# A change to a kernel

A Trainium2 kernel in raw Bass. Each change is traced through the code before it is run; then its result is given, and at the end why.

## The inputs

From the reference program:

~~~python
kernel_name = 'mk_vit_tower_d1_tok_img1024_r4_1ee65d'
~~~

The reference program's inputs, by name, type and shape:

~~~text
x: float32 [16, 3, 96, 96]
L0_tok_W: float32 [768, 256]
L0_tok_b: float32 [256]
L0_tok_cls_token: float32 [1, 1, 256]
L0_tok_pos_embedding: float32 [1, 37, 256]
L0_tok_gamma: float32 [256]
L0_tok_beta: float32 [256]
L0_attn_Wq: float32 [256, 256]
L0_attn_Wkv_short: float32 [256, 512]
L0_attn_Wkv_long: float32 [256, 512]
L0_attn_Wo: float32 [256, 256]
L0_attn_mix_weight: float32 []
L0_attn_decay_factor: float32 []
L0_ffn_expert_sel: float32 [32, 256]
L0_ffn_keys: float32 [32, 256, 128]
L0_ffn_values: float32 [32, 128, 256]
~~~

## The kernel

This version passes the check below. Parts that the changes do not touch are left out, as marked.

~~~python
from contextlib import ExitStack
import concourse.bass as bass
from concourse import mybir
F32 = mybir.dt.float32
F32R = mybir.dt.float32r
BF16 = mybir.dt.bfloat16
ALU = mybir.AluOpType
ACT = mybir.ActivationFunctionType
AX = mybir.AxisListType
P = 128
EPS = 1e-5
HEADS = 16
TOP = 4
Q, KS, VS, KL, VL, WO = range(6)
def vit_tower(nc, x, tok_w, tok_b, cls_token, pos, gamma, beta, wq, wkv_short, wkv_long, wo,
              mix_weight, decay_factor, expert_sel, keys, values, out):
    B, C, IMG, _ = x.shape
    PATCH = 16
    G = IMG // PATCH
    N = G * G + 1
    T = B * N
    D = tok_w.shape[1]
    DK = D // P
# ... lines 24 to 26 left out
    HD = D // HEADS
# ... lines 28 to 32 left out
    TILES = [(t, min(P, T - t)) for t in range(0, T, P)]
    NT = len(TILES)
    LAST = TILES[-1][1]
# ... lines 36 to 38 left out
    with ExitStack() as ctx:
        def sb(name, shape, dt=F32, to=ctx):
            return to.enter_context(nc.sbuf_tensor(name, shape, dt))
        def sem(name):
            return ctx.enter_context(nc.semaphore(name))
# ... lines 44 to 46 left out
        parity = sb("parity", [P, 2])
# ... lines 48 to 52 left out
        gam = sb("gam", [P, D])
        bet = sb("bet", [P, D])
        sel_t = [sb(f"sel_t_{p}", [P, DK, P], F32R) for p in ("hi", "lo")]
        h1 = sb("h1", [P, NT, D])
        xn = sb("xn", [P, 2, D])
        stats = sb("stats", [P, 6])
        mv = sb("mv", [P, 3, NT, 2])
        veps = sb("veps", [P, 3, NT])
        rstd = sb("rstd", [P, 3, NT])
        xt = [sb(f"xt_{p}", [P, DK, T], F32R) for p in ("hi", "lo")]
        w_raw = sb("w_raw", [P, DK, 6, D])
# ... lines 64 to 72 left out
        wt_raw = sb("wt_raw", [P, KT, D], to=early)
        wt = [sb(f"wt_{p}", [P, KT, D], F32R, to=early) for p in ("hi", "lo")]
        pick = sb("pick", [N, B, N], F32R, to=early)
        pos_b = sb("pos_b", [N, D], to=early)
        pos_split = [sb(f"pos_{p}", [N, D], F32R, to=early) for p in ("hi", "lo")]
        first_rows = sb("first_rows", [N, D], to=early)
        bias_rows = sb("bias_rows", [N, D], to=early)
        sel_raw = sb("sel_raw", [E, D], to=early)
        hg = sb("hg", [P, D], to=early)
# ... lines 82 to 84 left out
        v_sb = sb("v_sb", [P, 2, 2, D])
# ... lines 86 to 89 left out
        probs_n = sb("probs_n", [P, 2, NT * N2])
        row_max = sb("row_max", [P, 2 * NT])
        row_sum = sb("row_sum", [P, 2 * NT])
# ... lines 93 to 99 stand in the diff
        gate_e = sb("gate_e", [E, T])
        gate_t = sb("gate_t", [E, T])
        gate_x = sb("gate_x", [P, NT, E])
# ... lines 103 to 110 left out
        ps = ctx.enter_context(nc.psum_tensor("ps", [P, 8, 512], F32))
        v_dram = nc.dram_tensor("v_rows", [T, 2, D], F32, kind="Internal").ap()
        g_dram = nc.dram_tensor("gate_rows", [E, T], F32, kind="Internal").ap()
        x_landed = [sem(f"x_landed{c}") for c in range(C)]
        wt_landed = sem("wt_landed")
        pos_landed, cls_landed, bias_landed, gb_landed, sel_landed, scal_landed = (
            sem(s) for s in ("pos_landed", "cls_landed", "bias_landed", "gb_landed", "sel_landed", "scal_landed"))
        w_landed = [sem(f"w_landed{n}") for n in range(4)]
        k_landed = [sem(f"k_landed{i}") for i in range(RING)]
        v_landed = [sem(f"v_landed{i}") for i in range(RING)]
        g_landed = [sem(f"g_landed{i}") for i in range(RING)]
        x_sorted2 = sem("x_sorted2")
        x_sorted, zeros_done = sem("x_sorted"), sem("zeros_done")
        const_done = sem("const_done")
        pool_step = sem("pool_step")
        dve_step = sem("dve_step")
        wt_hi, wt_lo = sem("wt_hi"), sem("wt_lo")
        sel_turned, sel_hi, sel_lo = sem("sel_turned"), sem("sel_hi"), sem("sel_lo")
        patch_turned, patch_hi, patch_lo = sem("patch_turned"), sem("patch_hi"), sem("patch_lo")
        pos_ready = sem("pos_ready")
        bias_ready, mix_exp, mix_ready, parity_ready = sem("bias_ready"), sem("mix_exp"), sem("mix_ready"), sem("parity_ready")
        tok_done = sem("tok_done")
# ... lines 133 to 139 stand in the diff
        v_loaded = [sem("v_loaded0"), sem("v_loaded1")]
        k_copied, q_masked = sem("k_copied"), sem("q_masked")
# ... lines 142 to 149 stand in the diff
        logit_done, gate_exp, gate_top, gate_back, gate_out, gate_stored = (
            sem(s) for s in ("logit_done", "gate_exp", "gate_top", "gate_back",
                             "gate_out", "gate_stored"))
        k_split, v_split = sem("k_split"), sem("v_split")
        ek_hi, ev_hi = sem("ek_hi"), sem("ev_hi")
        up_done, relu_done, gated, h_hi, h_lo, down_done = (
            sem(s) for s in ("up_done", "relu_done", "gated", "h_hi", "h_lo", "down_done"))
        tile_done, res_ready = sem("tile_done"), sem("res_ready")
        out_stored = sem("out_stored")
        def f32(ap):
            return ap.bitcast(F32)
# ... lines 161 to 164 left out
        def patch_psum(bank):
            return ps[:, bank, 0:WG * BH].rearrange("p (w b h) -> p w b h", w=WG, b=B)
        st_ps = ps[0:N2, 0:2, 0:HQ]
        pt_ps = ps[:, 4:6, :].rearrange("p a n -> p (a n)")[0:N2, 0:HEADS * N]
# ... lines 169 to 172 left out
        def turned_ps(bank, n):
            return ps[:, bank, 0:DK * P].rearrange("p (k t) -> p k t", k=DK)[:, :, 0:n]
        def images_of(i):
            return min(B, -(-(TILES[i][0] + TILES[i][1]) // N))
        def qk_from_psum(eng, c, j):
            kind, h = j // DK, j % DK
            eng.wait_ge(qk_done, 3 * DK * c + j + 1)
            src = ps[:, 2 + j, 0:HALF]
            if kind == 0:
                nc.scalar.activation(qt[:, h, c * HALF:(c + 1) * HALF], src, ACT.Copy,
                                     scale=float(HD) ** -0.5).then_inc(qk_out_act, 1)
                return
            dst = kt[:, h, c * BHALF:(c + 1) * BHALF, kind - 1, :]
            src = src.rearrange("p (b n) -> p b n", n=N)
            if c == 0:
# ... lines 188 to 193 stand in the diff
            return ps[:, 6 + slot, 0:DK * N2]
        def down_ps(i):
# ... lines 196 to 201 stand in the diff
        X_TURN_AT = {B + 2: (0, 1), B + 3: (2,)}
        PROJECT_BANK = (0, 1, 0, 5, 4)
        block = ctx.enter_context(nc.Block())
        @block.sync
        def _(sp):
            for c in range(C):
                x_c = bass.AP(x.tensor, x.offset + c * IMG * IMG,
                              [[C * IMG * IMG, B], [PATCH * IMG, G], [1, PATCH * IMG]])
                sp.dma_start(x_in[:, c, :], x_c).then_inc(x_landed[c], 16)
            for n, (first, count, src) in enumerate(((Q, 1, wq), (KS, 2, wkv_short), (KL, 2, wkv_long), (WO, 1, wo))):
                sp.dma_start(w_raw[:, :, first:first + count, :].rearrange("p k a n -> p k (a n)"),
                             src.rearrange("(k p) n -> p k n", p=P)).then_inc(w_landed[n], 16)
            for vector, dst in ((gamma, gam), (beta, bet)):
                sp.dma_start(dst[:, :], vector.rearrange("(o d) -> o d", o=1).to_broadcast([P, D])).then_inc(gb_landed, 16)
            sp.dma_start(sel_raw[:, :], expert_sel).then_inc(sel_landed, 16)
            for n, one in enumerate((mix_weight, decay_factor)):
                sp.dma_start(scal[:, n:n + 1], one.rearrange("(o d) -> o d", o=1).to_broadcast([P, 1])).then_inc(scal_landed, 16)
            def load_keys(e, slot):
                sp.dma_start(raw_k[:, slot, :].rearrange("p (k f) -> p k f", k=DK),
                             keys[bass.ds(e, 1)].rearrange("o (k p) f -> p (o k) f", p=P)).then_inc(k_landed[slot], 16)
            def load_values(e, slot):
                sp.dma_start(raw_v[:, slot, :],
                             values[bass.ds(e, 1)].rearrange("o p n -> p (o n)")).then_inc(v_landed[slot], 16)
# ... lines 225 to 232 left out
            for i, (t0, n) in enumerate(TILES):
                sp.wait_ge(v_out[i % 2], i // 2 + 1)
                sp.dma_start(v_dram[t0:t0 + n], v_sb[0:n, i % 2]).then_inc(v_stored[i % 2], 16)
            sp.wait_ge(v_stored[0], 16 * ((NT + 1) // 2))
            sp.wait_ge(v_stored[1], 16 * (NT // 2))
            def load_v(b, slot):
                for n in range(2):
                    sp.dma_start(v_now[n * N:(n + 1) * N, slot, :],
                                 v_dram[bass.ds(b * N, N), n, :]).then_inc(v_loaded[slot], 16)
            load_v(0, 0)
            load_v(1, 1)
            with sp.Fori(2, B - 1, 2) as b:
                for u in range(2):
                    sp.wait_ge(pv_done, b + u - 1)
# ... lines 247 to 276 left out
            for i, (t0, n) in enumerate(TILES):
                sp.wait_ge(res_ready, i + 1)
                sp.dma_start(out[t0:t0 + n, :], h2[0:n, i, :]).then_inc(out_stored, 16)
            sp.wait_ge(out_stored, 16 * NT)
        @block.scalar
        def _(act):
            act.dma_start(pos_b[:, :], pos.rearrange("o n d -> (o n) d")).then_inc(pos_landed, 16)
            act.dma_start(bias_rows[:, :], tok_b.rearrange("(o d) -> o d", o=1).to_broadcast([N, D])).then_inc(bias_landed, 16)
# ... lines 285 to 287 left out
            act.activation(sorted_x(1), unsorted_x(1), ACT.Copy).then_inc(x_sorted2, 1)
            for g in range(2 * KT):
                act.wait_ge(patch_turned, g + 1)
                act.activation(patch_view(pt[0], g // 2, g % 2), patch_psum(g % 3), ACT.Copy).then_inc(patch_hi, 1)
                if g % 4 == 3:
                    c = g // 4
                    act.wait_ge(wt_landed, 16)
# ... lines 295 to 301 stand in the diff
            act.wait_ge(sel_turned, 1)
            act.activation(sel_t[0][:, :, 0:E], ps[:, 2, 0:DK * E].rearrange("p (k e) -> p k e", k=DK), ACT.Copy).then_inc(sel_hi, 1)
            def high_keys(e, low, u):
# ... lines 305 to 307 left out
                act.activation(ek[0][:, u], raw_k[:, u, :].rearrange("p (k f) -> p k f", k=DK), ACT.Copy).then_inc(ek_hi, 1)
            def high_values(e, low, u):
# ... lines 310 to 312 left out
                act.activation(ev[0][:, u], raw_v[:, u], ACT.Copy).then_inc(ev_hi, 1)
# ... lines 314 to 316 left out
            def turned_high(i, bank, turned, done):
                t0, n = TILES[i]
                act.wait_ge(turned, i + 1)
                act.activation(xt[0][:, :, t0:t0 + n], turned_ps(bank, n), ACT.Copy).then_inc(done, 1)
# ... lines 321 to 332 stand in the diff
                if i >= 2:
                    act.wait_ge(v_stored[0], 16 * (i // 2))
                for br in range(2):
                    last = act.activation(v_sb[0:n, 0, br, :], ps[0:n, 6, br * D:(br + 1) * D], ACT.Copy,
# ... lines 337 to 342 stand in the diff
                    act.wait_ge(st_done, b - 1)
                act.activation(k_now[:, slot], kt[:, :, bass.ds(b, 1)].rearrange("p k o n m -> p k (o n m)"),
                               ACT.Copy).then_inc(k_copied, 1)
            def exps(b, slot):
                act.wait_ge(sub_done, b + 1)
                act.activation(probs[:, slot, :], probs[:, slot, :], ACT.Exp).then_inc(exp_done, 1)
            def copy_probs(b, low, slot):
                act.wait_ge(p_turned, b + 1)
# ... lines 351 to 379 stand in the diff
                act.activation(o_split[0][:, :, t0:t0 + n], ot[:, :, t0:t0 + n], ACT.Copy).then_inc(o_hi, 1)
            for s in range(B - 2, B + 5):
                step(s, s, s, s % 2)
                for i in O_SPLIT_AT.get(s, ()):
                    attended_high(i)
                for i in X_TURN_AT.get(s, ()):
# ... lines 386 to 390 left out
            act.activation(gate_t[:, :].rearrange("p (c t) -> p c t", c=2), ps[0:E, 6:8, 0:HALF], ACT.Copy).then_inc(logit_out, 1)
            act.wait_ge(logit_turned, 1)
            act.activation(gate_x[:, 0:NT - 1, :], ps[:, 4, 0:(NT - 1) * E].rearrange("p (i e) -> p i e", e=E), ACT.Exp, scale=-1.0)
            act.activation(gate_x[0:LAST, NT - 1, :], ps[0:LAST, 4, (NT - 1) * E:NT * E], ACT.Exp, scale=-1.0).then_inc(gate_exp, 1)
            def relu(e, low, u):
# ... lines 396 to 398 left out
                act.activation(relu_h[:, u, :].rearrange("p (c t) -> p c t", c=2),
                               ps[:, 2 * (u % 2):2 * (u % 2) + 2, 0:HALF], ACT.Relu).then_inc(relu_done, 1)
            def high_part(e, low, u):
# ... lines 402 to 404 left out
                act.activation(hs[0][:, u, :], hg_f[:, u, :], ACT.Copy).then_inc(h_hi, 1)
# ... lines 406 to 426 left out
        def _(pe):
# ... lines 428 to 448 left out
            def embed(i):
                t0, n = TILES[i]
# ... lines 451 to 453 left out
                mm.then_inc(tok_done, 1)
            def turn_rows(i, bank, seen, slot, done):
                n = TILES[i][1]
                pe.wait_ge(xn_ready, seen)
                for k in range(DK):
                    mm = pe.transpose(ps[:, bank, k * P:k * P + n], xn[0:n, slot, k * P:(k + 1) * P], ident[0:n, 0:n])
                mm.then_inc(done, 1)
            def turn_first(i):
                if i >= 2:
                    pe.wait_ge(xt_lo, i - 1)
                turn_rows(i, i % 2, i + 1, i % 2, xn_turned)
# ... lines 465 to 467 left out
            for i, (t0, n) in enumerate(TILES):
                for p in range(2):
                    pe.matmul(ps[0:n, 3 + i, 0:D], pick[:].rearrange("p b n -> p (b n)")[:, t0:t0 + n],
# ... lines 471 to 477 left out
            for k in range(DK):
                mm = pe.transpose(ps[:, 2, k * E:(k + 1) * E], sel_raw[:, k * P:(k + 1) * P], ident[0:E, 0:E])
# ... lines 480 to 482 left out
            turn_first(0)
            embed(NT - 1)
            for i in range(1, FIRST_HALF_TILES):
                turn_first(i)
            def queries_keys(c, j):
                kind, h = (Q, KS, KL)[j // DK], j % DK
                for k in range(DK):
# ... lines 490 to 509 stand in the diff
                    pe.wait_ge(v_out[i % 2], i // 2)
                for k in range(DK):
# ... lines 512 to 521 stand in the diff
                if low >= 1:
                    pe.wait_ge(st_biased, b)
                for h in range(DK):
                    mm = pe.matmul(st_ps[:, h, :], k_now[:, u, h, :], q_now[:, u, h, :], start=True, stop=True)
                mm.then_inc(st_done, 1)
            def turn_scores(b, low, u):
# ... lines 528 to 530 left out
                for i, (t0, n) in enumerate(TILES):
                    mm = pe.transpose(s_ps(u)[0:n, i * N2:(i + 1) * N2], st_sb[:, u, t0:t0 + n], ident[0:N2, 0:N2])
                mm.then_inc(s_turned, 1)
            def turn_probs(b, low, u):
                pe.wait_ge(p_scaled, b + 1)
                if low >= 1:
                    pe.wait_ge(p_copied, b)
                for i, (t0, n) in enumerate(TILES):
                    mm = pe.transpose(pt_ps[:, t0:t0 + n], probs_n[0:n, u, i * N2:(i + 1) * N2], ident[0:n, 0:n])
                mm.then_inc(p_turned, 1)
            def weigh_values(b, low, u):
# ... lines 542 to 548 stand in the diff
                        mm = pe.matmul(o_ps(u)[32 * j:32 * j + 32, h * N2:(h + 1) * N2], v_now[:, u, 32 * pair:32 * pair + 32],
                                       pt_sb[:, u, pair * N2:(pair + 1) * N2], start=True, stop=True)
                mm.then_inc(pv_done, 1)
            def step(s, low, high, u):
                if low >= 1 and high <= B:
                    turn_scores(s - 1, low - 1, (u + 1) % 2)
                if high < B:
                    scores(s, low, u)
                if low >= 3 and high <= B + 2:
# ... lines 558 to 570 stand in the diff
                if i >= 2:
                    pe.wait_ge(h2_ready, i - 1)
                for k in range(DK):
                    mm = three(ps[0:n, PROJECT_BANK[i], 0:D], [a[:, k, t0:t0 + n] for a in o_split],
                               [a[:, k, WO, :] for a in w], k == 0, k == DK - 1)
                mm.then_inc(wo_done, 1)
            def turn_second(i):
# ... lines 578 to 584 stand in the diff
                    pe.wait_ge(st_biased, B)
                    pe.wait_ge(sub_done, B)
                for i in PROJECT_AT.get(s, ()):
                    project(i)
                for i in X_TURN_AT.get(s, ()):
                    turn_second(i)
            def logits(c):
                for k in range(DK):
                    mm = three(ps[:, 6 + c, 0:HALF], [a[:, k, :] for a in sel_t],
                               [a[:, k, c * HALF:(c + 1) * HALF] for a in xt], k == 0, k == DK - 1)
                return mm
            def up_half(u, c):
                for k in range(DK):
                    mm = three(ps[:, 2 * (u % 2) + c, 0:HALF], [a[:, u, k, :] for a in ek],
                               [a[:, k, c * HALF:(c + 1) * HALF] for a in xt], k == 0, k == DK - 1)
                return mm
            def expert_up(e, low, u):
                pe.wait_ge(k_split, e + 1)
                if low >= 2:
                    pe.wait_ge(relu_done, e - 1)
# ... lines 605 to 611 stand in the diff
            project(NT - 1)
# ... lines 613 to 619 stand in the diff
                pe.wait_ge(h_lo, e + 1)
                pe.wait_ge(v_split, e + 1)
                for i, (t0, n) in enumerate(TILES):
                    mm = three(down_ps(i)[0:n], [a[:, u % 2, t0:t0 + n] for a in hs], [a[:, u, :] for a in ev],
                               False, last, skip_group_check=True)
                    if last:
                        mm.then_inc(tile_done, 1)
                if not last:
                    mm.then_inc(down_done, 1)
            pe.wait_ge(logit_out, 1)
            for i, (t0, n) in enumerate(TILES):
                mm = pe.transpose(ps[0:n, 4, i * E:(i + 1) * E], gate_t[:, t0:t0 + n], ident[0:E, 0:E])
# ... lines 632 to 635 left out
            for i, (t0, n) in enumerate(TILES):
                mm = pe.transpose(ps[:, 6:8, :].rearrange("p a n -> p (a n)")[0:E, t0:t0 + n], gates_top[0:n, i, :], ident[0:n, 0:n])
# ... lines 638 to 641 left out
            for i in range((NT + 1) // 2):
                pe.matmul(ps[:, 4 + i, :], zeros[:, 0:P], zeros[:, :], start=True, stop=False, skip_group_check=True)
# ... lines 644 to 650 left out
        def _(dve):
            count = [0]
            def chain(ins):
                count[0] += 1
                ins.then_inc(dve_step, 1)
                dve.wait_ge(dve_step, count[0])
# ... lines 657 to 659 left out
            for a in pt:
                last = dve.memset(f32(a[:].rearrange("p k (b n) -> p k b n", n=N)[:, :, :, 0]), 0.0)
            last.then_inc(zeros_done, 1)
# ... lines 663 to 670 left out
            dve.tensor_tensor(pos_split[1][:, :], pos_b[:, :], f32(pos_split[0][:, :]), ALU.subtract).then_inc(pos_ready, 1)
            for g in range(2 * KT):
# ... lines 673 to 676 left out
                dve.tensor_tensor(patch_view(pt[1], g // 2, g % 2), patch_psum(g % 3),
                                  f32(patch_view(pt[0], g // 2, g % 2)), ALU.subtract).then_inc(patch_lo, 1)
                if g % 4 == 3:
                    c = g // 4
                    dve.wait_ge(wt_hi, c + 1)
                    dve.tensor_tensor(wt[1][:, 2 * c:2 * c + 2, :], wt_raw[:, 2 * c:2 * c + 2, :],
                                      f32(wt[0][:, 2 * c:2 * c + 2, :]), ALU.subtract).then_inc(wt_lo, 1)
            dve.wait_ge(const_done, 6)
            dve.wait_ge(scal_landed, 32)
            chain(dve.tensor_copy(dist[:, 0, :], dist_i[:, :]))
            chain(dve.tensor_scalar(dist[:, 1, :], dist[:, 0, :], -1.0, None, ALU.mult))
            chain(dve.tensor_tensor(dist[:, 0, :], dist[:, 0, :], dist[:, 1, :], ALU.max))
            chain(dve.tensor_scalar(scal[:, 3:4], scal[:, 1:2], -1.0, 1.0, ALU.mult, ALU.add))
            dve.tensor_scalar(dist[:, 1, :], dist[:, 0, :], -1.0, scal[0:N2, 3:4], ALU.mult, ALU.mult).then_inc(bias_ready, 1)
            dve.wait_ge(mix_exp, 1)
            chain(dve.tensor_scalar(scal[:, 6:7], scal[:, 2:3], 1.0, None, ALU.add))
            chain(dve.reciprocal(scal[:, 4:5], scal[:, 6:7]))
            chain(dve.tensor_scalar(scal[:, 5:6], scal[:, 4:5], -1.0, 1.0, ALU.mult, ALU.add))
            dve.tensor_reduce(parity[:, :], head_mask[:, :].rearrange("p (j t) -> p t j", t=2), AX.X, ALU.add).then_inc(mix_ready, 1)
            dve.wait_ge(gb_landed, 32)
# ... lines 697 to 702 stand in the diff
                    dve.wait_ge(var_ready, made[0])
                made[0] += 1
                chain(dve.bn_stats(stats[0:src.shape[0], :], src))
                dve.bn_aggr(mv[0:src.shape[0], which, i, :], stats[0:src.shape[0], :]).then_inc(var_ready, 1)
            def normed(which, i, n, rstd_seen, src, slot, turned, seen):
                dve.wait_ge(rstd_ready, rstd_seen)
                if seen >= 1:
                    dve.wait_ge(turned, seen)
                dve.tensor_scalar(xn[0:n, slot, :], src, mv[0:n, which, i, 0:1], rstd[0:n, which, i:i + 1],
                                  ALU.subtract, ALU.mult).then_inc(xn_ready, 1)
            def turned_low(i, bank, high, done):
                t0, n = TILES[i]
# ... lines 715 to 743 stand in the diff
                n = TILES[i][1]
                dve.wait_ge(v_done, i + 1)
                if i >= 2:
                    dve.wait_ge(v_stored[1], 16 * (i // 2))
                for br in range(2):
                    last = dve.tensor_scalar(v_sb[0:n, 1, br, :], ps[0:n, 7, br * D:(br + 1) * D],
                                             scal[0:n, 4 + br:5 + br], None, ALU.mult)
                last.then_inc(v_out[1], 1)
            dve.wait_ge(qk_out_act, 4 * DK)
            dve.memset(ps[:, 2:4, (NT - 1) * N2:NT * N2], 0.0).then_inc(s_cleared, 1)
            dve.wait_ge(const_done, 7)
            def add_bias(b, low, u):
# ... lines 756 to 758 left out
                dve.tensor_tensor(st_sb[:, u, :].rearrange("p (c h n) -> p c h n", c=DK, n=N),
                                  st_ps.rearrange("p c (h n) -> p c h n", n=N),
                                  bias_t[:, :].rearrange("p (a o n) -> p a o n", a=1, o=1).to_broadcast([N2, DK, HH, N]),
                                  ALU.add).then_inc(st_biased, 1)
# ... lines 763 to 767 left out
            def less_max(b, low, u):
                dve.wait_ge(max_done, b + 1)
                if low >= 2:
                    dve.wait_ge(p_scaled, b - 1)
                dve.tensor_tensor(probs[:, u, :].rearrange("p (g n) -> p g n", n=N),
                                  s_ps(u).rearrange("p (g n) -> p g n", n=N),
                                  row_max[:, :].rearrange("p (g o) -> p g o", o=1).to_broadcast([P, 2 * NT, N]),
                                  ALU.subtract).then_inc(sub_done, 1)
            def sums(b, low, u):
# ... lines 777 to 779 left out
                dve.tensor_reduce(row_sum[:, :], probs[:, u, :].rearrange("p (g n) -> p g n", n=N), AX.X, ALU.add).then_inc(sum_done, 1)
            def inverse(b, low, u):
                dve.wait_ge(sum_done, b + 1)
# ... lines 783 to 793 stand in the diff
                if low >= 1 and high <= B:
                    image_max(s - 1, low - 1, (u + 1) % 2)
                if low >= 2 and high <= B + 1:
                    inverse(s - 2, low - 2, u)
                if low >= 1 and high <= B:
# ... lines 799 to 813 stand in the diff
                dve.tensor_tensor(o_split[1][:, :, t0:t0 + n], ot[:, :, t0:t0 + n], f32(o_split[0][:, :, t0:t0 + n]),
                                  ALU.subtract).then_inc(o_lo, 1)
            def add_attended(i):
                n = TILES[i][1]
                dve.wait_ge(wo_done, i + 1)
                dve.tensor_tensor(h2[0:n, i, :], ps[0:n, PROJECT_BANK[i], 0:D], h1[0:n, i, :], ALU.add).then_inc(h2_ready, 1)
                dve.wait_ge(h2_ready, i + 1)
                moments(2, i, h2[0:n, i, :])
            def norm_second(i):
                turned, seen = (xn_turned, NT - 1 + i) if i < 1 else (x2_turned, i - 1)
                normed(2, i, TILES[i][1], 2 * NT + i + 1, h2[0:TILES[i][1], i, :], (NT + i) % 2, turned, seen)
            for s in range(B - 2, B + 5):
                step(s, s, s, s % 2)
                for i in O_SPLIT_AT.get(s, ()):
                    attended_low(i)
                for i in PROJECT_AT.get(s, ()):
                    add_attended(i)
                for i in NORM_AT.get(s, ()):
                    norm_second(i)
                for i in X_TURN_AT.get(s, ()):
                    turned_low(i, 2 + i % 2, x2_hi, x2_lo)
# ... lines 835 to 846 left out
            for i in range(NT):
                last = dve.max(top8[:, i, :], gates[:, i, :])
            chain(last)
            chain(dve.memset(top8[:, :, TOP:8], -1.0))
            for i in range(NT):
                last = dve.match_replace(gates_rest[:, i, :], top8[:, i, :], gates[:, i, :], 0.0)
            chain(last)
            dve.tensor_tensor(gates_top[:, :, :], gates[:, :, 0:E], gates_rest[:, :, 0:E], ALU.subtract).then_inc(gate_top, 1)
            dve.wait_ge(gate_back, 1)
            dve.tensor_copy(gate_t[:, :], ps[:, 6:8, :].rearrange("p a n -> p (a n)")[0:E, 0:T]).then_inc(gate_out, 1)
            def apply_gate(e, low, u):
# ... lines 858 to 861 left out
                dve.tensor_tensor(hg_f[:, u % 2, :], relu_h[:, u, :], gate_all[:, u % RING, :], ALU.mult).then_inc(gated, 1)
            def low_part(e, u):
                dve.wait_ge(h_hi, e + 1)
                dve.tensor_tensor(hs[1][:, u % 2, :], hg_f[:, u % 2, :], f32(hs[0][:, u % 2, :]), ALU.subtract).then_inc(h_lo, 1)
# ... lines 866 to 876 left out
            for i in range(NT):
                n = TILES[i][1]
                dve.wait_ge(tile_done, min(NT, 2 * (i // 2) + 2))
                dve.tensor_tensor(h2[0:n, i, :], down_ps(i)[0:n], h2[0:n, i, :], ALU.add).then_inc(res_ready, 1)
        @block.gpsimd
        def _(pool):
            count = [0]
            def chain(ins):
                count[0] += 1
                ins.then_inc(pool_step, 1)
                pool.wait_ge(pool_step, count[0])
            chain(pool.memset(ident[:, :], 0.0))
            pool.affine_select(out=ident[:, :], in_=ident[:, :], compare_op=ALU.not_equal, fill=1.0, base=0,
                               pattern=[[-1, P]], channel_multiplier=1).then_inc(const_done, 2)
            chain(pool.memset(f32(pick[:, :, :]), 0.0))
            pool.affine_select(out=pick[:, :, :], in_=f32(pick[:, :, :]), compare_op=ALU.not_equal, fill=1.0, base=0,
                               pattern=[[0, B], [-1, N]], channel_multiplier=1).then_inc(const_done, 1)
            chain(pool.memset(head_mask[:, :], 1.0))
            chain(pool.affine_select(out=head_mask[:, :], in_=head_mask[:, :], compare_op=ALU.is_ge, fill=0.0, base=0,
# ... lines 896 to 902 left out
                               pattern=[[0, N]], channel_multiplier=-1).then_inc(const_done, 1)
            def inverse_std(which, i, n, seen):
                pool.wait_ge(var_ready, seen)
# ... lines 906 to 922 stand in the diff
                                   ALU.subtract).then_inc(k_split, 1)
            def rest_of_values(e, u):
                pool.wait_ge(ev_hi, e + 1)
                pool.tensor_tensor(ev[1][:, u], raw_v[:, u], f32(ev[0][:, u]), ALU.subtract).then_inc(v_split, 1)
# ... lines 927 to 929 left out
            pool.wait_ge(qk_out_act, 4 * DK)
            def mask_queries(b, low, u):
                if low >= 2:
                    pool.wait_ge(st_done, b - 1)
                q3 = qt[:, :, bass.ds(b * N, N)].rearrange("p k (o n) -> p k o n", o=1).to_broadcast([P, DK, HH, N])
                m3 = head_mask[:, :].rearrange("p (a h o) -> p a h o", a=1, o=1).to_broadcast([P, DK, HH, N])
                pool.tensor_tensor(q_now[:, u].rearrange("p k (h n) -> p k h n", n=N), q3, m3, ALU.mult).then_inc(q_masked, 1)
            def scale_probs(b, low, u):
                pool.wait_ge(inv_done, b + 1)
                if low >= 2:
                    pool.wait_ge(p_turned, b - 1)
                pool.tensor_tensor(probs_n[:, u, :].rearrange("p (g n) -> p g n", n=N),
# ... lines 942 to 963 stand in the diff
                for u in range(RING):
                    rest_of_keys(e + (u + 2), (u + 2) % RING)
                    rest_of_values(e + (u - RING), u)
# ... lines 967 to 973 left out
def kernel(**inputs):
# ... lines 975 to 980 left out
    for name in _INS:
        a = _np.ascontiguousarray(inputs[name])
        arrays[f"in_{name}_dram"] = a
        args.append(nc.dram_tensor(f"in_{name}_dram", a.shape, _mybir.dt.from_np(a.dtype), kind="ExternalInput").ap())
# ... lines 985 to 991 left out
~~~

## The check

Each version is built for the chip and then run in the instruction-level simulator with its race detector on. The run must end, and the outputs must be finite and agree with the reference within bounds. A version can fail by a data race, a semaphore race, a deadlock, NaN or inf, wrong values, a read of memory that it has not written, or a refusal by the build. The simulator fills memory that was never written with NaN and refuses most reads of bytes that still belong to an earlier tile. The race detector takes semaphore waits and drains, with what follows from them, as order. Queue order serves between TensorE's matmuls and transposes, except in the row-tile case below; on another engine it does not order a compute instruction's write after an earlier compute instruction's read, whatever the distance. It also counts as data races, when nothing orders them, two engines on one PSUM bank and 32-partition quadrant, reads included; two matmuls from different row tiles of one tiling mode into one bank and quadrant; and two Pool instructions in which different Q7 cores both read or both write the same 16 partitions, the cores being counted from each operand's start partition. A wait on an engine's compute instruction covers its earlier compute instructions. Most reads of SBUF or PSUM bytes last written under another tensor's name are refused, padding included.

## Change 1, to the kernel above

~~~diff
--- before.py
+++ after.py
@@ -93,7 +93,7 @@
         row_inv = sb("row_inv", [P, 2, 2 * NT])
         pt_sb = sb("pt_sb", [N2, 2, HEADS * N])
         v_now = sb("v_now", [N2, 2, D])
-        o_part = sb("o_part", [P, DK, N])
+        o_part = sb("o_part", [P, 2, 2, DK, N])
         ot = sb("ot", [P, DK, T])
         o_split = [sb(f"o_{p}", [P, DK, T], F32R) for p in ("hi", "lo")]
         h2 = sb("h2", [P, NT, D])
@@ -133,7 +133,7 @@
         h1_ready, logit_out, logit_turned = sem("h1_ready"), sem("logit_out"), sem("logit_turned")
         var_ready, rstd_ready = sem("var_ready"), sem("rstd_ready")
         xn_ready, xn_turned, xt_hi, xt_lo = sem("xn_ready"), sem("xn_turned"), sem("xt_hi"), sem("xt_lo")
-        w_hi, w_split = sem("w_hi"), sem("w_split")
+        w_hi, w_lo_dve, w_lo_pool = sem("w_hi"), sem("w_lo_dve"), sem("w_lo_pool")
         qk_done, qk_out_act, qk_out_dve = sem("qk_done"), sem("qk_out_act"), sem("qk_out_dve")
         v_done, v_out = sem("v_done"), [sem("v_out0"), sem("v_out1")]
         v_stored = [sem("v_stored0"), sem("v_stored1")]
@@ -142,8 +142,8 @@
         st_done, st_biased, s_turned = sem("st_done"), sem("st_biased"), sem("s_turned")
         max_done, sub_done, exp_done, sum_done, inv_done = (
             sem(s) for s in ("max_done", "sub_done", "exp_done", "sum_done", "inv_done"))
-        p_scaled, p_turned, p_copied, pv_done, half_out, o_out = (
-            sem(s) for s in ("p_scaled", "p_turned", "p_copied", "pv_done", "half_out", "o_out"))
+        p_scaled, p_turned, p_copied, pv_done, halves_out, o_out = (
+            sem(s) for s in ("p_scaled", "p_turned", "p_copied", "pv_done", "halves_out", "o_out"))
         s_cleared = sem("s_cleared")
         o_hi, o_lo, wo_done = sem("o_hi"), sem("o_lo"), sem("wo_done")
         h2_ready, x2_turned, x2_hi, x2_lo = sem("h2_ready"), sem("x2_turned"), sem("x2_hi"), sem("x2_lo")
@@ -188,6 +188,10 @@
                 nc.scalar.activation(dst, src, ACT.Copy).then_inc(qk_out_act, 1)
             else:
                 nc.vector.tensor_copy(dst, src).then_inc(qk_out_dve, 1)
+        def low_of_weights(eng, m, done):
+            eng.wait_ge(w_hi, m + 1)
+            eng.tensor_tensor(w[1][:, :, W_ORDER[m], :], w_raw[:, :, W_ORDER[m], :], f32(w[0][:, :, W_ORDER[m], :]),
+                              ALU.subtract).then_inc(done, 1)
         def s_ps(slot):
             return ps[:, 2 + slot, 0:NT * N2]
         def o_ps(slot):
@@ -196,6 +200,11 @@
             return ps[:, 4 + i // 2, (i % 2) * D:(i % 2) * D + D]
         FIRST_HALF_TILES = -(-HALF // P)
         WARM_UP = 8
+        TURN_BEHIND = 4
+        W_ORDER = (Q, KS, KL, VS, VL, WO)
+        NORM_ORDER = ((0, 0), (0, 1), (1, 0), (0, 2), (1, 1), (2, 0), (1, 2), (2, 1), (0, 3), (3, 0), (2, 2), (0, 4), (3, 1),
+                      (1, 3), (3, 2), (1, 4), (2, 3), (2, 4), (3, 3), (3, 4))
+        MOMENTS_ORDER = tuple(m for m in NORM_ORDER if m[0] < 2)
         O_SPLIT_AT = {B - 2: (0,), B - 1: (1,), B: (2,), B + 3: (3,)}
         PROJECT_AT = {B: (0, 1), B + 1: (2,), B + 3: (3,)}
         NORM_AT = {B + 1: (0, 1), B + 2: (2,), B + 4: (3,)}
@@ -295,7 +304,7 @@
                     act.activation(wt[0][:, 2 * c:2 * c + 2, :], wt_raw[:, 2 * c:2 * c + 2, :], ACT.Copy).then_inc(wt_hi, 1)
             act.wait_ge(scal_landed, 32)
             act.activation(scal[:, 2:3], scal[:, 0:1], ACT.Exp, scale=-1.0).then_inc(mix_exp, 1)
-            for n, landed in ((Q, 0), (KS, 1), (KL, 2), (VS, 1), (VL, 2), (WO, 3)):
+            for n, landed in zip(W_ORDER, (0, 1, 2, 1, 2, 3)):
                 act.wait_ge(w_landed[landed], 16)
                 act.activation(w[0][:, :, n, :], w_raw[:, :, n, :], ACT.Copy).then_inc(w_hi, 1)
             act.wait_ge(zeros_done, 1)
@@ -321,12 +330,10 @@
             for i in range(NT):
                 turned_high(i, i % 2, xn_turned, xt_hi)
                 if i == FIRST_HALF_TILES - 1:
-                    for j in range(3):
+                    for j in range(TURN_BEHIND + 1):
                         qk_from_psum(act, 0, j)
-            for j in range(3, 3 * DK):
+            for j in range(TURN_BEHIND + 1, 3 * DK):
                 qk_from_psum(act, 0, j)
-            for j in range(DK):
-                qk_from_psum(act, 1, j)
             def copy_values(i):
                 n = TILES[i][1]
                 act.wait_ge(v_done, i + 1)
@@ -337,6 +344,9 @@
                                           scale=scal[0:n, 4 + br:5 + br])
                 last.then_inc(v_out[0], 1)
             act.wait_ge(mix_ready, 1)
+            copy_values(0)
+            for j in range(DK):
+                qk_from_psum(act, 1, j)
             act.wait_ge(qk_out_dve, 2 * DK)
             def copy_keys(b, low, slot):
                 if low >= 2:
@@ -351,29 +361,31 @@
                 if low >= 2:
                     act.wait_ge(pv_done, b - 1)
                 act.activation(pt_sb[:, slot, :], pt_ps, ACT.Copy).then_inc(p_copied, 1)
-            def own_half(b, low, u):
+            def own_halves(b, low, u):
                 act.wait_ge(pv_done, b + 1)
-                if low >= 1:
-                    act.wait_ge(o_out, b)
-                act.activation(o_part[:, :, :], o_ps(u).rearrange("p (k t n) -> p k t n", k=DK, t=2)[:, :, 0, :],
-                               ACT.Copy, scale=parity[:, 0:1]).then_inc(half_out, 1)
+                if low >= 2:
+                    act.wait_ge(o_out, b - 1)
+                for t in range(2):
+                    last = act.activation(o_part[:, u, t], o_ps(u).rearrange("p (k t n) -> p k t n", k=DK, t=2)[:, :, t, :],
+                                          ACT.Copy, scale=parity[:, t:t + 1])
+                last.then_inc(halves_out, 1)
             def step(s, low, high, u):
                 if high + 1 < B:
                     copy_keys(s + 1, low + 1, (u + 1) % 2)
                 if low >= 5 and high <= B + 4:
-                    own_half(s - 5, low - 5, (u + 1) % 2)
+                    own_halves(s - 5, low - 5, (u + 1) % 2)
                 if low >= 1 and high <= B:
                     exps(s - 1, (u + 1) % 2)
                 if low >= 3 and high <= B + 2:
                     copy_probs(s - 3, low - 3, (u + 1) % 2)
             copy_keys(0, 0, 0)
-            for s in range(6):
+            for s in range(8):
                 step(s, s, s, s % 2)
-                if 2 * s < NT:
-                    copy_values(2 * s)
-            with act.Fori(6, B - 3, 2) as s:
+                if s % 2 == 0 and 2 <= s < NT:
+                    copy_values(s)
+            with act.Fori(8, B - 3, 2) as s:
                 for u in range(2):
-                    step(s + u, 6, B - 3, u)
+                    step(s + u, 8, B - 3, u)
             def attended_high(i):
                 t0, n = TILES[i]
                 act.wait_ge(o_out, images_of(i))
@@ -490,20 +502,6 @@
                     mm = three(ps[:, 2 + j, 0:HALF], [a[:, k, kind, h * P:(h + 1) * P] for a in w],
                                [a[:, k, c * HALF:(c + 1) * HALF] for a in xt], k == 0, k == DK - 1)
                 mm.then_inc(qk_done, 1)
-            pe.wait_ge(w_split, 3)
-            pe.wait_ge(sel_lo, 1)
-            pe.wait_ge(xt_lo, FIRST_HALF_TILES)
-            for j in range(3 * DK):
-                if j >= 1:
-                    pe.wait_ge(h1_ready, j)
-                queries_keys(0, j)
-                if j == 2:
-                    for i in range(FIRST_HALF_TILES, NT):
-                        turn_first(i)
-            pe.wait_ge(xt_lo, NT)
-            for j in range(3 * DK):
-                pe.wait_ge(qk_out_act, j + 1)
-                queries_keys(1, j)
             def values_of(i):
                 t0, n = TILES[i]
                 if i >= 2:
@@ -512,10 +510,32 @@
                     mm = three(ps[0:n, 6 + i % 2, :].rearrange("p (a n) -> p a n", a=2), [a[:, k, t0:t0 + n] for a in xt],
                                [a[:, k, VS:VL + 1:2, :] for a in w], k == 0, k == DK - 1)
                 mm.then_inc(v_done, 1)
+            pe.wait_ge(w_lo_dve, 2)
+            pe.wait_ge(w_lo_pool, 1)
+            pe.wait_ge(sel_lo, 1)
+            pe.wait_ge(xt_lo, FIRST_HALF_TILES)
+            for j in range(3 * DK):
+                if j >= 1:
+                    pe.wait_ge(h1_ready, j)
+                queries_keys(0, j)
+                if j == TURN_BEHIND:
+                    for i in range(FIRST_HALF_TILES, NT):
+                        turn_first(i)
+            pe.wait_ge(w_lo_dve, 3)
+            pe.wait_ge(w_lo_pool, 2)
+            pe.wait_ge(qk_out_act, 5)
+            values_of(0)
+            pe.wait_ge(xt_lo, NT)
+            for j in range(3 * DK):
+                pe.wait_ge(qk_out_act, j + 1)
+                if j == 4:
+                    pe.wait_ge(v_out[0], 1)
+                queries_keys(1, j)
+            pe.wait_ge(qk_out_dve, 2 * DK)
+            values_of(1)
             pe.wait_ge(qk_out_dve, 2 * DK)
             pe.wait_ge(qk_out_act, 4 * DK)
             pe.wait_ge(s_cleared, 1)
-            pe.wait_ge(w_split, 5)
             def scores(b, low, u):
                 pe.wait_ge(q_masked, b + 1)
                 pe.wait_ge(k_copied, b + 1)
@@ -542,7 +562,7 @@
                 pe.wait_ge(p_copied, b + 1)
                 pe.wait_ge(v_loaded[u], 16 * b + (32 - 16 * u))
                 if low >= 2:
-                    pe.wait_ge(o_out, b - 1)
+                    pe.wait_ge(halves_out, b - 1)
                 for h in range(DK):
                     for j in range(HH // 2):
                         pair = h * (HH // 2) + j
@@ -558,13 +578,13 @@
                     turn_probs(s - 3, low - 3, (u + 1) % 2)
                 if low >= 4 and high <= B + 3:
                     weigh_values(s - 4, low - 4, u)
-            for s in range(6):
+            for s in range(8):
                 step(s, s, s, s % 2)
-                for i in range(2 * s, min(2 * s + 2, NT)):
-                    values_of(i)
-            with pe.Fori(6, B - 3, 2) as s:
+                if s + 2 < NT:
+                    values_of(s + 2)
+            with pe.Fori(8, B - 3, 2) as s:
                 for u in range(2):
-                    step(s + u, 6, B - 3, u)
+                    step(s + u, 8, B - 3, u)
             def project(i):
                 t0, n = TILES[i]
                 pe.wait_ge(o_lo, i + 1)
@@ -578,7 +598,7 @@
                 if i >= 2:
                     pe.wait_ge(x2_lo, i - 1)
                 turn_rows(i, 2 + i % 2, NT + i + 1, (NT + i) % 2, x2_turned)
-            pe.wait_ge(w_split, 6)
+            pe.wait_ge(w_lo_pool, 3)
             for s in range(B - 2, B + 5):
                 step(s, s, s, s % 2)
                 if s == B:
@@ -605,7 +625,7 @@
                 up_half(u, 0)
                 up_half(u, 1).then_inc(up_done, 1)
             pe.wait_ge(x2_lo, FIRST_HALF_TILES)
-            pe.wait_ge(o_out, B - 1)
+            pe.wait_ge(halves_out, B - 1)
             logits(0)
             pe.wait_ge(k_split, 1)
             up_half(0, 0)
@@ -613,7 +633,7 @@
             turn_second(NT - 2)
             turn_second(NT - 1)
             pe.wait_ge(x2_lo, NT)
-            pe.wait_ge(o_out, B)
+            pe.wait_ge(halves_out, B)
             logits(1).then_inc(logit_done, 1)
             up_half(0, 1).then_inc(up_done, 1)
             def expert_down(e, u, last):
@@ -697,6 +717,8 @@
             dve.wait_ge(sel_hi, 1)
             dve.tensor_tensor(sel_t[1][:, :, 0:E], ps[:, 2, 0:DK * E].rearrange("p (k e) -> p k e", k=DK),
                               f32(sel_t[0][:, :, 0:E]), ALU.subtract).then_inc(sel_lo, 1)
+            for m in range(0, len(W_ORDER), 2):
+                low_of_weights(dve, m, w_lo_dve)
             made = [0]
             def moments(which, i, src):
                 if made[0]:
@@ -715,29 +737,26 @@
                 dve.wait_ge(high, i + 1)
                 dve.tensor_tensor(xt[1][:, :, t0:t0 + n], turned_ps(bank, n), f32(xt[0][:, :, t0:t0 + n]),
                                   ALU.subtract).then_inc(done, 1)
-            order = []
-            for s in range(NT + 3):
-                if s < NT:
-                    t0, n = TILES[s]
-                    dve.wait_ge(tok_done, s + 1)
-                    moments(0, s, ps[0:n, 3 + s, 0:D])
-                    order.append((0, s))
-                if 0 <= s - 1 < NT:
-                    i = s - 1
-                    t0, n = TILES[i]
-                    dve.wait_ge(rstd_ready, order.index((0, i)) + 1)
-                    chain(dve.scalar_tensor_tensor(hg[0:n, :], ps[0:n, 3 + i, 0:D], mv[0:n, 0, i, 0:1], gam[0:n, :],
-                                                   ALU.subtract, ALU.mult))
-                    dve.scalar_tensor_tensor(h1[0:n, i, :], hg[0:n, :], rstd[0:n, 0, i:i + 1], bet[0:n, :],
-                                             ALU.mult, ALU.add).then_inc(h1_ready, 1)
-                    dve.wait_ge(h1_ready, i + 1)
-                    moments(1, i, h1[0:n, i, :])
-                    order.append((1, i))
-                if 0 <= s - 2 < NT:
-                    i = s - 2
-                    normed(1, i, TILES[i][1], order.index((1, i)) + 1, h1[0:TILES[i][1], i, :], i % 2, xn_turned, i - 1)
-                if 0 <= s - 3 < NT:
-                    turned_low(s - 3, (s - 3) % 2, xt_hi, xt_lo)
+            def first_norm(i):
+                n = TILES[i][1]
+                dve.wait_ge(rstd_ready, MOMENTS_ORDER.index((0, i)) + 1)
+                chain(dve.scalar_tensor_tensor(hg[0:n, :], ps[0:n, 3 + i, 0:D], mv[0:n, 0, i, 0:1], gam[0:n, :],
+                                               ALU.subtract, ALU.mult))
+                dve.scalar_tensor_tensor(h1[0:n, i, :], hg[0:n, :], rstd[0:n, 0, i:i + 1], bet[0:n, :],
+                                         ALU.mult, ALU.add).then_inc(h1_ready, 1)
+                dve.wait_ge(h1_ready, i + 1)
+                moments(1, i, h1[0:n, i, :])
+            for stage, i in NORM_ORDER:
+                n = TILES[i][1]
+                if stage == 0:
+                    dve.wait_ge(tok_done, i + 1)
+                    moments(0, i, ps[0:n, 3 + i, 0:D])
+                elif stage == 1:
+                    first_norm(i)
+                elif stage == 2:
+                    normed(1, i, n, MOMENTS_ORDER.index((1, i)) + 1, h1[0:n, i, :], i % 2, xn_turned, i - 1)
+                else:
+                    turned_low(i, i % 2, xt_hi, xt_lo)
             for j in range(DK, 3 * DK):
                 qk_from_psum(dve, 1, j)
             def copy_values(i):
@@ -783,11 +802,6 @@
                 if low >= 2:
                     dve.wait_ge(p_scaled, b - 1)
                 dve.reciprocal(row_inv[:, u, :], row_sum[:, :]).then_inc(inv_done, 1)
-            def own_halves(b, u):
-                dve.wait_ge(half_out, b + 1)
-                dve.scalar_tensor_tensor(ot[:, :, bass.ds(b * N, N)],
-                                         o_ps(u).rearrange("p (k t n) -> p k t n", k=DK, t=2)[:, :, 1, :],
-                                         parity[:, 1:2], o_part[:, :, :], ALU.mult, ALU.add).then_inc(o_out, 1)
             def step(s, low, high, u):
                 if low >= 2 and high <= B + 1:
                     sums(s - 2, low - 2, u)
@@ -799,15 +813,13 @@
                     less_max(s - 1, low - 1, (u + 1) % 2)
                 if high < B:
                     add_bias(s, low, u)
-                if low >= 5 and high <= B + 4:
-                    own_halves(s - 5, (u + 1) % 2)
-            for s in range(6):
+            for s in range(8):
                 step(s, s, s, s % 2)
-                if 2 * s + 1 < NT:
-                    copy_values(2 * s + 1)
-            with dve.Fori(6, B - 3, 2) as s:
+                if s % 2 == 1 and s < NT:
+                    copy_values(s)
+            with dve.Fori(8, B - 3, 2) as s:
                 for u in range(2):
-                    step(s + u, 6, B - 3, u)
+                    step(s + u, 8, B - 3, u)
             def attended_low(i):
                 t0, n = TILES[i]
                 dve.wait_ge(o_hi, i + 1)
@@ -906,17 +918,10 @@
                 chain(pool.tensor_scalar(veps[0:n, which, i:i + 1], mv[0:n, which, i, 1:2], EPS, None, ALU.add))
                 pool.tensor_tensor(rstd[0:n, which, i:i + 1], veps[0:n, which, i:i + 1], neg_half[0:n, :],
                                    ALU.pow).then_inc(rstd_ready, 1)
-            def rest_of_weights(m):
-                n = (Q, KS, KL, VS, VL, WO)[m]
-                pool.wait_ge(w_hi, m + 1)
-                pool.tensor_tensor(w[1][:, :, n, :], w_raw[:, :, n, :], f32(w[0][:, :, n, :]), ALU.subtract).then_inc(w_split, 1)
-            seen = 0
-            for s in range(NT + 1):
-                for which, i in ((0, s), (1, s - 1)):
-                    if 0 <= i < NT:
-                        seen += 1
-                        inverse_std(which, i, TILES[i][1], seen)
-                rest_of_weights(s)
+            for m in range(1, len(W_ORDER), 2):
+                low_of_weights(pool, m, w_lo_pool)
+            for seen, (which, i) in enumerate(MOMENTS_ORDER):
+                inverse_std(which, i, TILES[i][1], seen + 1)
             def rest_of_keys(e, u):
                 pool.wait_ge(ek_hi, e + 1)
                 pool.tensor_tensor(ek[1][:, u], raw_k[:, u, :].rearrange("p (k f) -> p k f", k=DK), f32(ek[0][:, u]),
@@ -942,22 +947,28 @@
                                    probs[:, u, :].rearrange("p (g n) -> p g n", n=N),
                                    row_inv[:, u, :].rearrange("p (g o) -> p g o", o=1).to_broadcast([P, 2 * NT, N]),
                                    ALU.mult).then_inc(p_scaled, 1)
+            def join_halves(b, u):
+                pool.wait_ge(halves_out, b + 1)
+                pool.tensor_tensor(ot[:, :, bass.ds(b * N, N)], o_part[:, u, 0], o_part[:, u, 1], ALU.add).then_inc(o_out, 1)
             def step(s, low, high, u):
                 if low >= 2 and high <= B + 1:
                     scale_probs(s - 2, low - 2, u)
+                if low >= 6 and high <= B + 5:
+                    join_halves(s - 6, u)
                 if high + 2 < B:
                     mask_queries(s + 2, low + 2, u)
             mask_queries(0, 0, 0)
             mask_queries(1, 1, 1)
-            for s in range(6):
+            for s in range(8):
                 step(s, s, s, s % 2)
-            with pool.Fori(6, B - 3, 2) as s:
+            with pool.Fori(8, B - 3, 2) as s:
                 for u in range(2):
-                    step(s + u, 6, B - 3, u)
-            for s in range(B - 2, B + 2):
+                    step(s + u, 8, B - 3, u)
+            for s in range(B - 2, B + 6):
                 step(s, s, s, s % 2)
-            for i, (t0, n) in enumerate(TILES):
-                inverse_std(2, i, n, 2 * NT + i + 1)
+                for i in PROJECT_AT.get(s, ()):
+                    inverse_std(2, i, TILES[i][1], 2 * NT + i + 1)
+            inverse_std(2, NT - 1, LAST, 2 * NT + NT)
             for e in range(RING, AHEAD + 2):
                 rest_of_keys(e, e % RING)
             with pool.Fori(AHEAD, E - 2 * RING + 1, RING) as e:
~~~

### Trace

1. Hunks in order.
- `o_part` becomes `[P, 2, 2, DK, N]`.
- `w_split` becomes `w_lo_dve` and `w_lo_pool`; `half_out` becomes `halves_out`.
- `low_of_weights` is added, along with `TURN_BEHIND`, `W_ORDER`, `NORM_ORDER` and `MOMENTS_ORDER`.
- Scalar: weight order by `zip`, five early evacuations, `copy_values(0)` moved ahead of the second query half, `own_halves` on both parities, eight peeled steps.
- TensorE: `values_of(0)` and `values_of(1)` moved forward (banks 6 and 7), new weight waits, `halves_out` in place of `o_out` in three places.
- Vector: low weights, a listed norm order, `own_halves` removed.
- Pool: low weights, `join_halves` into `ot`, inverse deviations interleaved in the tail.

2. Sizes. `NORM_ORDER` runs to tile 4, so NT = 5. Query banks `2 + j` for j < 3·DK must end at 7, so DK = 2 and D = 256. `TILES` serves both T = B·N and HEADS·N, so B = 16. N = G²+1 with five tiles gives N = 37, T = 592, HALF = 296, FIRST_HALF_TILES = 3, LAST = 80. `images_of` gives 4, 7, 11, 14, 16. `o_part` grows from 296 to 1184 bytes per partition; the total cannot be formed from the printed lines.

3. Weights. `W_ORDER` zipped with (0,1,2,1,2,3) pairs Q, KS, KL, VS, VL, WO with the same loads as before. Vector takes m = 0, 2, 4 (Q, KL, VL); Pool takes m = 1, 3, 5 (KS, VS, WO). Do the TensorE waits cover each read? Queries and keys need Q, KL, KS: `w_lo_dve` 2 and `w_lo_pool` 1. Values need VL and VS: 3 and 2. Projection needs WO: `w_lo_pool` 3. The high parts follow through `eng.wait_ge(w_hi, m + 1)`. Vector already stood behind `sel_hi`, which Scalar issues after all six `w_hi`, so the new Vector waits add no cycle. Covered.

4. Norm order. The filtered list is (0,0),(0,1),(1,0),(0,2),(1,1),(1,2),(0,3),(0,4),(1,3),(1,4). `first_norm` calls `moments(1, i)` at its end, so `var_ready` counts in that sequence, and Pool enumerates the same list. `first_norm(0)` waits `rstd_ready` 1; `normed` of tile 0 waits 3; tile 4 waits 10. The indices agree. `stats` and `hg` are reused only after the `var_ready` and `h1_ready` waits.

5. Can the delayed turn deadlock? TensorE runs j = 0..4 first, needing `xt_lo` 3 and `h1_ready` up to 4. Vector reaches (3,2) needing only turns 0 to 2, and (1,3) stands before it. Turn 2 needs `xn_ready` 3 from (2,2), and `xt_lo` 1 from (3,0). `embed(NT - 1)` follows only `turn_first(0)`, whose row comes from (2,0), ahead of (0,4). Scalar evacuates j = 0..4 after its third turn, matching `TURN_BEHIND + 1`. TensorE then turns tiles 3 and 4, fed by (2,3) and (2,4); j = 5 needs `h1_ready` 5 from (1,4), which precedes (3,3). No cycle.

6. Early values. `values_of(0)` writes bank 6, last used by j = 4 of the first half. `pe.wait_ge(qk_out_act, 5)` counts exactly that evacuation. Scalar posts 6, then runs `copy_values(0)`, which needs `v_done` 1 and `mix_ready`, both posted without needing second-half queries. The second half's j = 4 rewrites bank 6 only after `pe.wait_ge(v_out[0], 1)`. `values_of(1)` uses bank 7 after `qk_out_dve` 4, the fourth Vector evacuation, j = 5. Banks are free.

7. `v_sb` now gets bytes earlier; does an early tensor still need them? The latest printed early reader is `hg`, finished at `h1_ready` 5. TensorE waited that at j = 5 before `values_of(0)`, so `v_done` 1 carries it to Scalar. The embeddings are earlier TensorE work. This closes for printed readers; what lies in the left-out allocations is unseen.

8. Remaining values. TensorE issues tiles 2, 3, 4 after steps 0, 1, 2; Scalar copies 2 and 4 after steps 2 and 4; Vector copies 1 and 3 after steps 1 and 3. Tile 3 waits `v_out[1]` 1: Vector's step 1 needs `s_turned` 1 and `st_done` 2, both issued by TensorE's step 1 before `values_of(3)`. Tile 4 waits `v_out[0]` 2 from Scalar's step 2, whose `sub_done` 2 follows from TensorE's step 2. At step 4 `weigh_values(0)` overwrites bank 6, but `v_loaded[0]` 32 comes only after SP saw all stores, hence `copy_values(4)`. Scalar reaches that copy since `turn_probs(1)` precedes `weigh_values(0)`. No bank conflict and no cycle.

9. Halves. At step s Scalar handles image s−5 in slot (s+1)%2, Pool image s−6 in slot s%2; each equals the image's parity. Image 2, at s = 7, waits `o_out` 1, the join of image 0. In the dynamic loop Scalar's low is 8−5 = 3, so the wait stays; trips 8, 10, 12 cover steps 8 to 13, and the tail starts at 14. Middle trip s = 10: Scalar waits `o_out` 4 for image 5, posted by Pool's join of image 3 at step 9, which needs `halves_out` 4 from Scalar's step 8. No circle.

10. PSUM reuse after removing Vector's read: only Scalar reads `o_ps` now, both halves before `last.then_inc(halves_out, 1)`. `weigh_values` of image b waits `halves_out` b−1, meaning image b−2, the same bank. Logits into banks 6 and 7 wait 15 and 16, images 14 and 15. Closed.

11. Legality. The Trainium skill's PSUM page bars GpSimd from PSUM; `join_halves` reads `o_part` and writes `ot`, both SBUF. Views are `[P, 2, 37]` throughout. Both slices of a slot are written before `halves_out`. `parity[:, 1:2]` comes from the same reduce as column 0, under `mix_ready`. One parity is zero per partition, so the sum keeps the former meaning. The GPSIMD page warns of different cores on successive Pool instructions; both inputs were made by Scalar behind a semaphore, and all start at partition 0.

12. Tail. Pool step 16 joins image 10, giving `o_out` 11 for `attended_high(2)`, before `inverse_std(2, 0)` waits `var_ready` 11. TensorE's step 16 needs only `p_scaled` 14, `sub_done` 16 and `halves_out` 11, then projects. Step 17: `scale_probs(15)` and join 11 precede the wait for 13. Step 19 joins image 13 (`o_out` 14) before waiting for projection 3, whose split needs exactly 14. Steps 20 and 21 join 14 and 15; `project(4)` can then run, and the last inverse follows. `norm_second(0)` at step 17 finds `rstd_ready` 11 from Pool's step 16.

13. Former order through Vector's `o_out`: `up_half(0, 0)` writes bank 0, last read by `add_attended(2)`. `pe.wait_ge(x2_lo, FIRST_HALF_TILES)` is met by Vector's step 19, after that read at step 17. `attended_low` reads `ot` behind `o_hi`, which carries Scalar's `o_out` wait. Ordered.

14. Weighing. No printed line yields a fault. The riskiest new access is `values_of(0)` in bank 6 between the two query halves, closed by `qk_out_act` 5 before it and `v_out[0]` 1 after it. Residual risk lies in the left-out allocations. The forecast is a pass.

Verdict before the run: it passes the check (chance of passing: 88 in 100).

### Result

The version passed the check.

## Why change 1 passed

A near version failed with a data race:

~~~text
PsumBankConflict: PSUM bank conflict (core 0): Activation READ(ps) and the earlier PE WRITE(ps) both use PSUM bank 6, partitions 0-31, and nothing orders them: the earlier instruction is PE instruction #198 and engine Activation is only synchronized with PE instructions through #182.
Prior Instruction I-1153 :  PE Matmult out=[dt.float32@ps_set+3072:[[4096, 128], [1, 512]]] in=[dt.float32r@w_hi_set+2048:[[3072, 128], [512, 2], [1, 256]], dt.float32r@xt_lo_set+592:[[1184, 128], [1, 128]]] start_tensor_calc=False stop_tensor_calc=True tile_size=(128, 128) tile_position=(0, 0)  update:S[v_done]++1
[cut]
~~~

From that version to this one (the hunks that bear on the fault; 5 others are left out):

~~~diff
--- before.py
+++ after.py
@@ -347,4 +345,7 @@
                 last.then_inc(v_out[0], 1)
             act.wait_ge(mix_ready, 1)
+            copy_values(0)
+            for j in range(DK):
+                qk_from_psum(act, 1, j)
             act.wait_ge(qk_out_dve, 2 * DK)
             def copy_keys(b, low, slot):
@@ -523,9 +524,13 @@
             pe.wait_ge(w_lo_dve, 3)
             pe.wait_ge(w_lo_pool, 2)
+            pe.wait_ge(qk_out_act, 5)
             values_of(0)
             pe.wait_ge(xt_lo, NT)
             for j in range(3 * DK):
                 pe.wait_ge(qk_out_act, j + 1)
+                if j == 4:
+                    pe.wait_ge(v_out[0], 1)
                 queries_keys(1, j)
+            pe.wait_ge(qk_out_dve, 2 * DK)
             values_of(1)
             pe.wait_ge(qk_out_dve, 2 * DK)
~~~

The easiest place to break was bank 6 between the two query halves. `values_of(0)` writes `ps[0:n, 6 + i % 2, :]`, and first-half j = 4 had just filled `ps[:, 2 + j, 0:HALF]`, the same bank, for Scalar to evacuate. `pe.wait_ge(qk_out_act, 5)` holds the write until that fifth evacuation is done.

The near version lacked that line. Its message names a v_done matmul at ps+3072, which is 6·512, as the earlier PE write, with Scalar synchronised only through PE #182. The reader is not named. It is likely `qk_from_psum(act, 0, 4)`, whose `qk_done` wait ends at j = 4. Four transposes, six matmuls of j = 5 and six of `values_of(0)` make 16, and 182 + 16 = 198.

The rule is the check's: two engines on one bank and quadrant need order. The PSUM page says the hardware raises PSUM_COLLISION and does not arbitrate.

On the other side, `pe.wait_ge(v_out[0], 1)` keeps second-half j = 4 off the values. It cannot close a circle, because `copy_values(0)` now precedes `act.wait_ge(qk_out_dve, 2 * DK)`. The added `pe.wait_ge(qk_out_dve, 2 * DK)` guards bank 7 before `values_of(1)`. Removing either of these two alone is not run.

The trace in hindsight. The forecast was right. Step 6 decided it: it names the fifth evacuation and the `v_out[0]` wait on bank 6, the guards around the near version's fault. Step 12 is false in "needs only p_scaled 14, sub_done 16 and halves_out 11": printed lines there also wait `st_biased` 16, `p_copied` 13 and, for image 12, `v_loaded[0]` 224; none closes a circle. Step 7 rested on left-out allocations, and step 8 on the left-out waits of `image_max` and `add_bias`. Step 11's claim that one parity is zero per partition leans on partly hidden mask lines. The pass settles these for the simulator, not for a chip.

To carry over. When a matmul group is moved earlier into a PSUM bank that another engine is still evacuating, check for a wait on that evacuation before it, and for a wait on its own copy-out before the bank's next writer, with the copy-out placed so that the waits form no circle.
